# A change to a kernel

A Trainium2 kernel in raw Bass. Each change is traced through the code before it is run; then its result is given, and at the end why.

## The inputs

The reference program's inputs, by name, type and shape:

~~~text
x: float32 [12500, 48]
src: int32 [200000]
dst: int32 [200000]
edge_attr_16: float32 [200000, 16]
edge_attr_32: float32 [200000, 32]
edge_weight1: float32 [200000, 1]
L0_gnn_W1: float32 [128, 128]
L0_gnn_b1: float32 [128]
L0_gnn_W2: float32 [128, 48]
L0_gnn_b2: float32 [48]
L2_gnn_theta_w: float32 [48, 48]
L2_gnn_theta_b: float32 [48]
L2_gnn_phi_w: float32 [48, 48]
L2_gnn_phi_b: float32 [48]
L3_gnn_W1: float32 [112, 128]
L3_gnn_b1: float32 [128]
L3_gnn_W2: float32 [128, 128]
L3_gnn_b2: float32 [128]
L3_gnn_W3: float32 [128, 48]
L3_gnn_b3: float32 [48]
~~~

## The kernel

This version passes the check below. Parts that the changes do not touch are left out, as marked.

~~~python
import concourse.bass as bass
from concourse import mybir
from contextlib import ExitStack
P = 128
D = 48
TJ = 4
CHUNK = P * TJ
CH = 4
GROUP = CH * CHUNK
RING = 2 * CH
NODE_BLOCKS = 7
SEARCH_BLOCK = 256
SEARCH_STEP = 9
SEARCH_RING = 11
SEARCH_OWN = 8
# ... lines 16 to 35 stand in the diff
        self.turn = turn + k // RING
        self.n = turn * RING + k
        self.pair = self.slot // 2
        self.at_pair_start = self.slot % 2 == 0
        self.fixed = isinstance(self.n, int)
def by_chunks(stages, count):
    in_steps([(lag, lambda n, stage=stage: stage(Chunk(0, n))) for lag, stage in stages], count)
def in_steps(stages, count):
    for step in range(count + max(lag for lag, _ in stages)):
        for lag, stage in stages:
            if lag <= step < count + lag:
                stage(step - lag)
def build(nc, x_in, src_in, dst_in, dst_prev_in, ea0_in, ea3_in, bound_in, w_in,
# ... lines 49 to 56 left out
    B = N // P
    E = dst_in.shape[0]
    EC = E // P
# ... lines 60 to 62 left out
    GROUPS = E // GROUP
    TURNS = GROUPS // 2
    NCH = src_in.shape[1]
    STREAM = NCH * CHUNK // QUADS
    DUOS = -(-NCH // 2)
    HALVES = GROUPS
    NQ = B // NODE_BLOCKS
    HID = L0_W1.shape[1]
    PICKS = stream_picks(NCH)
# ... lines 72 to 75 left out
    SPAN = PICK_SPAN
    PICK_GROUPS = -(-B // SPAN)
# ... lines 78 to 89 left out
    widths = [D, D + 1, D, D]
# ... lines 91 to 101 left out
    with ctx:
# ... lines 103 to 106 left out
        def over(first, stop, name, shape, dt):
            need = mybir.dt.size(dt)
            for n in shape[1:]:
                need *= n
            assert place_of[first] + need <= place_of[stop]
            return nc.alloc_sbuf_tensor_at(name, shape, dt, offset=place_of[first], align_bytes=32)
# ... lines 113 to 124 left out
        ident = sb("ident", [P, P])
# ... lines 126 to 128 left out
        w2_0 = sb("w2_0", [P, D])
        w2_3 = sb("w2_3", [P, HID])
        w3_3 = sb("w3_3", [P, D])
# ... lines 132 to 137 left out
        b1_0 = sb("b1_0", [P, 1])
        b1_3 = sb("b1_3", [P, 1])
        b2_3 = sb("b2_3", [P, 1])
# ... lines 141 to 146 left out
        e_dst = sb("e_dst", [P, EC], i32)
        e_prev = sb("e_prev", [P, EC], i32)
        e_w = sb("e_w", [P, EC])
        e_all = sb("e_all", [P, 3 * EC])
# ... lines 151 to 153 left out
        pick_id_i = sb("pick_id_i", [P, SPAN + PICK_GROUPS], i32)
        pick_id = sb("pick_id", [P, SPAN + PICK_GROUPS])
# ... lines 156 to 170 left out
        idx = sb("idx", [P, NCH, TJ], i32)
        idx4 = e_dst[:, :].rearrange("p (n j) -> p n j", j=TJ)
        G = sb("G", [P, RING, TJ, 112])
        G4 = G[:, :, :, :].rearrange("p a b c -> p (a b c)")[:, 0:RING * TJ * WIDE]\
            .rearrange("p (a j w) -> p a j w", j=TJ, w=WIDE)
        K = sb("K", [P, RING, CHUNK])
        H1 = sb("H1", [P, 4, CHUNK])
        block_more = K[:, 0:2, :].bitcast(i32).rearrange("p a (i e) -> p (a i) e", e=SEARCH_BLOCK)
        S = sb("S", [P, 4, CHUNK])
        S_duo = S[:, :, :].rearrange("p (a i) n -> p a (i n)", a=2)
        O = sb("O", [P, RING, TJ * WIDE])
        mask_f = sb("mask_f", [P, RING // 2, 2 * CHUNK])
        mask_h = mask_f[:, :, :].bitcast(bf16)
        ex = sb("ex", [P, EC // TJ, TJ])
        R = sb("R", [P, 2, NODE_BLOCKS, WIDE])
        u = sb("u", [P, 2, NODE_BLOCKS, D])
        u2 = sb("u2", [P, 2, NODE_BLOCKS, D])
# ... lines 188 to 193 stand in the diff
        onehot = over("K", "S", "onehot", [P, PICK_RING, PICK_GROUPS, P], f32r)
        edge_onehot = [over("e_prev", "e_w", "edge_onehot0", [P, PICK_GROUPS, P], f32r),
                       over("H1", "S", "edge_onehot1", [P, PICK_GROUPS, P], f32r)]
        unchosen = over("e_halves", "pick_id_i", "unchosen", [P, NP_ALL, SPAN], f8)
        pick_i = over("K4", "H1", "pick_i", [P, 2, NP_ALL], i32)
        pick_work = over("H1", "S3", "pick_work", [P, 3, 2, NP_ALL], f32)
        pick_x, pick_s, pick_t = (pick_work[:, i, :, :] for i in range(3))
        pT_duo = ctx.enter_context(nc.psum_tensor("pT", [P, 2, CHUNK], f32))
        pT = [pT_duo[:, i, :] for i in range(2)]
        pEven = ctx.enter_context(nc.psum_tensor("pEven", [P, 2, CHUNK], f32))
        pOdd = ctx.enter_context(nc.psum_tensor("pOdd", [P, 2, CHUNK], f32))
        pRows = ctx.enter_context(nc.psum_tensor("pRows", [P, 2, CHUNK], f32))
# ... lines 206 to 214 stand in the diff
        before = pH2[0][:, 0:NODE_BLOCKS * WIDE].rearrange("p (b w) -> p b w", w=WIDE)
        span_id = pH2[0][:, NODE_BLOCKS * WIDE:NODE_BLOCKS * WIDE + PICK_GROUPS]
        edge_span_id = {l: [bank[:, SPAN * D:SPAN * D + PICK_GROUPS] for bank in edge_sum[l]] for l in (0, 3)}
        assert SPAN * D + PICK_GROUPS <= CHUNK
# ... lines 219 to 270 left out
        def per_layer(name, layers=(0, 1, 2, 3)):
            return {l: sem(f"{name}{l}") for l in layers}
# ... lines 273 to 275 left out
        MLP = (0, 3)
# ... lines 277 to 283 left out
        weighted = per_layer("weighted", (1,))
        transposed = per_layer("transposed", MLP)
        src_copied = per_layer("src_copied", MLP)
# ... lines 287 to 290 left out
        picks_marked = per_layer("picks_marked", STREAMED)
        picks_summed = per_layer("picks_summed", STREAMED)
        picks_placed = per_layer("picks_placed", (1,))
        turned_out = per_layer("turned_out", STREAMED)
        stream_mask_in = [sem(f"stream_mask_in{i}") for i in range(2)]
        dst_spread = per_layer("dst_spread", MLP)
        hidden1 = per_layer("hidden1_", MLP)
        relu1 = per_layer("relu1_", MLP)
# ... lines 299 to 304 stand in the diff
        half_stored = [sem(f"half_stored{i}") for i in range(2)]
        KROWS = {0: 128, 3: 112}
        FIRST_DUO = {1: 0, 2: 2}
        SPLIT_BEFORE = {0: 0, 1: 1, 2: 1 + NQ, 3: 2 + NQ}
        EDGE_PICKS_BEFORE = {0: 0, 3: len(EDGE_PICKS[0])}
        def edge_pick_at(l, n):
            return EDGE_PICKS[l].index(n) if n in EDGE_PICKS[l] else None
        def edge_row_count(l, i):
            return 16 * (i // 2 + 1 + (sum(k % 2 == i % 2 for k in range(len(EDGE_PICKS[0]))) if l == 3 else 0))
        def gathers_of(l, n):
            if l in MLP and n in EDGE_PICKS[l]:
                return [j for j in range(TJ) if j != PICK_COLUMN]
            picked = l in STREAMED and n in PICKS and n // 2 >= FIRST_DUO[l]
            return [j for j in range(TJ) if not (picked and j == PICK_COLUMN)]
# ... lines 319 to 324 stand in the diff
        def column(v):
            return v.rearrange("(h o) -> h o", o=1)
        def on_all(v):
            return v.rearrange("(o d) -> o d", o=1).to_broadcast([P, D])
        weight_loads = [
# ... lines 330 to 333 left out
            (w2_0[:, :], L0_W2), (w2_3[:, :], L3_W2), (w3_3[:, :], L3_W3),
            (wq[0:D, 0, 1, :], thetaT_in), (wq[D + 1:2 * D + 1, 1, 1, :], thetaT_in),
            (phi2[0:D, 0, :], phiT_in), (phi2[D + 1:2 * D + 1, 1, :], phiT_in),
            (b1_0[:, :], column(L0_b1)), (b1_3[:, :], column(L3_b1)), (b2_3[:, :], column(L3_b2)),
# ... lines 338 to 341 left out
        first_view = first_rows[0:E, :].rearrange("(n p j) d -> n p j d", p=P, j=TJ)
        block = ctx.enter_context(nc.Block())
        @block.sync
        def _(sp):
# ... lines 346 to 352 left out
            sp.dma_start(e_dst[:, :], dst_in.rearrange("(p c) -> p c", p=P)).then_inc(edges_in, 16)
            sp.dma_start(e_prev[:, :], dst_prev_in.rearrange("(p c) -> p c", p=P)).then_inc(edges_in, 16)
            sp.dma_start(pick_i[:, 0, :], pick_rows_in.rearrange("(p i) -> p i", p=P)).then_inc(pick_in, 16)
            sp.dma_start(pick_i[:, 1, :], pick_cols_in).then_inc(pick_in, 16)
            def store_h(v, q):
                sp.wait_ge(h_made[v], q + 1)
                bs = slice(q * NODE_BLOCKS, (q + 1) * NODE_BLOCKS)
                sp.dma_start(table[v].rearrange("(p b) d -> p b d", p=P)[:, bs, :],
                             h[:, bs, 0:widths[v]]).then_inc(h_stored[v], 16)
# ... lines 362 to 366 left out
            for l in range(4):
# ... lines 368 to 372 left out
                def load_masks(half, l=l):
                    if half >= HALVES:
                        return
                    if half >= 2:
                        sp.wait_ge(scanned[l], CH // 2 * (half - 1))
                    cols = CH * QUAD * TJ
                    mrow, rows = (decay_row, mask_f) if l == 1 else (restart_row, mask_h)
                    by_stream = mrow[0:QUADS * STREAM].rearrange("(a e) -> a e", a=QUADS)
                    first, stop = half * cols, min((half + 1) * cols, STREAM)
# ... lines 382 to 395 left out
                def store_half(half, l=l, rows_view=rows_view):
                    sp.wait_ge(turned_out[l], half + 1)
                    first, chunks = half % 2 * CH, range(half * CH, min((half + 1) * CH, NCH))
                    sp.dma_start(rows_view[chunks.start:chunks.stop, :, :].rearrange("c p w -> p c w"),
                                 O[:, first:first + len(chunks), 0:TJ * WIDE]).then_inc(half_stored[half % 2], 16)
                def load(c, l=l):
# ... lines 402 to 405 left out
                    pair = slice(c.slot, c.slot + 2)
                    edges = bass.ds(c.n * CHUNK, 2 * CHUNK)
                    if l in MLP:
                        if not first_turn:
                            sp.wait_ge(transposed[l], done)
                        for i in range(2):
                            sp.dma_start(G[:, c.slot + i, :, 64:112],
                                         first_view[bass.ds(c.n + i, 1), :, :, :].rearrange("o p j d -> (o p) j d"))\
                              .then_inc(first_in[c.pair], 16)
                        if not first_turn:
                            sp.wait_ge(hidden1[l], done)
                        ks = K[:, pair, :].rearrange("k c n -> k (c n)")
                        if l == 0:
                            sp.dma_start(ks[48:64, :], ea0_in[0:16, edges]).then_inc(ea_in[c.pair], 16)
                            sp.dma_start(ks[112:128, :], ea0_in[16:32, edges]).then_inc(ea_in[c.pair], 16)
                        else:
                            sp.dma_start(ks[48:64, :], ea3_in[:, edges]).then_inc(ea_in[c.pair], 16)
                    if not first_turn:
                        sp.wait_ge(scanned[l], done)
                    sp.dma_start(mask_h[:, c.pair, 0:2 * CHUNK],
# ... lines 426 to 432 stand in the diff
                            sp.wait_ge(edges_marked, EDGE_PICKS_BEFORE[l] + k - 1)
                        row = (FIRST_PICK[l] + k) * P
                        sp.dma_start(mask_f[:, 2 * (k % 2), CHUNK:CHUNK + P],
                                     pick_row[row:row + P].rearrange("(o n) -> o n", o=1).to_broadcast([P, P]))\
                          .then_inc(edge_row_in[k % 2], 16)
# ... lines 438 to 444 stand in the diff
                if l == 2:
                    sp.wait_ge(picks_marked[1], DUOS)
# ... lines 447 to 457 left out
                else:
                    by_chunks([(RING, store), (0, load), (0, load_edge_rows)], NCH)
                if l in STREAMED:
                    for half in range(2):
                        sp.wait_ge(half_stored[half], 16 * TURNS * l)
                    for a in range(QUADS - 1):
                        end_row = (NCH - 1) * CHUNK + (a + 1) * QUAD * TJ - 1
                        sp.dma_start(tail[:, a, :], prefix[l][end_row:end_row + 1, :].to_broadcast([P, WIDE]))\
                          .then_inc(tails_in, 16)
# ... lines 467 to 472 stand in the diff
                    for a in range(QUADS):
                        sp.dma_start(e_w[a * QUAD:(a + 1) * QUAD, :].rearrange("r (g p) -> r g p", p=QUAD),
                                     ex_row[a * STREAM:a * STREAM + E // QUADS].rearrange("(g r p) -> r g p", r=QUAD, p=QUAD))\
                          .then_inc(ex_in, 16)
                if l == 1:
                    for q in range(NQ):
                        sp.wait_ge(hq_copied, 4 * q + 4)
                        bs = slice(q * NODE_BLOCKS, (q + 1) * NODE_BLOCKS)
# ... lines 481 to 485 left out
            for q in range(NQ):
                sp.wait_ge(out_made, q + 1)
                bs = slice(q * NODE_BLOCKS, (q + 1) * NODE_BLOCKS)
                sp.dma_start(out.rearrange("(p b) d -> p b d", p=P)[:, bs, :], x[:, bs, :]).then_inc(out_stored, 16)
            sp.wait_ge(out_stored, 16 * NQ)
            for stored in rows_stored + half_stored:
                sp.wait_ge(stored, 16 * TURNS * 2)
# ... lines 493 to 498 left out
        def _(pool):
            pool.iota(node_id_i[:, :], pattern=[[1, B + 1]], base=-1, channel_multiplier=B).then_inc(node_id_set, 1)
            pool.iota(pick_id_i[:, 0:SPAN], pattern=[[1, SPAN]], base=0, channel_multiplier=0).then_inc(node_id_set, 1)
            pool.iota(pick_id_i[:, SPAN:SPAN + PICK_GROUPS], pattern=[[1, PICK_GROUPS]], base=0,
                      channel_multiplier=PICK_GROUPS).then_inc(node_id_set, 1)
            pool.memset(ident[:, :], 0.0).then_inc(ident_set, 1)
# ... lines 505 to 525 left out
            for l in range(4):
# ... lines 527 to 533 left out
                for n in range(NCH):
                    slot = n % RING
# ... lines 536 to 543 left out
                    if l in STREAMED and n >= RING and n % 2 == 0:
                        pool.wait_ge(scanned[l], (n - RING) // 2 + 1)
                    rows, at = (G, idx) if l in MLP else (G4, idx4)
                    for j in gathers_of(l, n):
                        pool.indirect_dma_start(rows[:, slot, j, 0:widths[l]], None, table[l],
                                                bass.IndirectOffsetOnAxis(ap=at[:, n, j:j + 1], axis=0))\
                            .then_inc(gathered[slot], 16)
# ... lines 551 to 553 left out
                if l in MLP:
                    for stored in rows_stored:
                        pool.wait_ge(stored, 16 * TURNS * layers_stored)
                else:
                    for stored in half_stored:
                        pool.wait_ge(stored, 16 * TURNS * layers_stored)
# ... lines 560 to 574 left out
        def _(act):
# ... lines 576 to 608 left out
            act.dma_start(e_w[:, :], w_in.rearrange("(p c) -> p c", p=P)).then_inc(w_edge_in, 16)
            act.wait_ge(wq_zeroed, 2)
            for part, data in weight_loads:
                act.dma_start(part, data).then_inc(weights_in, 16)
# ... lines 613 to 628 left out
            act.activation(e_max[:, :], e_w[:, :], ACT.Exp).then_inc(ex_made, 1)
# ... lines 630 to 634 left out
            def copy_hT(q):
# ... lines 636 to 638 left out
                act.activation(K[0:2 * (D + 1), q % 2, 0:CHUNK - P], pT[q % 2][0:2 * (D + 1), 0:CHUNK - P], ACT.Copy)
                act.activation(K[0:D + 1, q % 2, CHUNK - P:CHUNK], pT[q % 2][0:D + 1, CHUNK - P:CHUNK], ACT.Copy)\
                   .then_inc(hT_copied, 1)
            def copy_products(q):
                bs = slice(q * NODE_BLOCKS, (q + 1) * NODE_BLOCKS)
                for i, (first, stop) in enumerate(PAIRED):
                    act.wait_ge(hq_made, 2 * q + i + 1)
                    made = pQ[i][q % 2][:, 0:(stop - first) * 2 * D].rearrange("p (b k d) -> p b k d", k=2, d=D)
                    act.activation(hq[:, bs, :][:, first:stop, :], made[:, :, 0, :], ACT.Copy).then_inc(hq_copied, 1)
                    act.activation(h[:, q * NODE_BLOCKS + first:q * NODE_BLOCKS + stop, 0:D], made[:, :, 1, :], ACT.Copy)\
                       .then_inc(hq_copied, 1)
            for l in range(4):
                def copy_src(c, l=l):
                    act.wait_ge(transposed[l], c.n + 1)
                    if not (c.fixed and c.n < RING):
                        act.wait_ge(hidden1[l], c.n - (RING - 1))
# ... lines 655 to 663 stand in the diff
                    act.activation(H1[:, c.slot % 4, :], bank[:, :], ACT.Relu, bias=b1_3[:, :])\
# ... lines 665 to 672 stand in the diff
                    if d == 0:
                        act.wait_ge(ex_turned, 1)
                    act.wait_ge(picks_placed[l], d + 1)
                    for n in chunks_of(d):
                        for j in range(TJ):
                            picked = j not in gathers_of(l, n)
                            g = G4[:, n % RING, j, 0:D + (0 if picked else 1)]
                            last = act.activation(g, g, ACT.Copy, scale=ex[:, n, j:j + 1])
                            if picked:
# ... lines 682 to 694 stand in the diff
                    in_steps([(0, weight_rows)], DUOS)
                v = l + 1
# ... lines 697 to 711 left out
        def _(pe):
# ... lines 713 to 715 left out
            def multiply_h():
                pe.wait_ge(wq_made, 1)
                pe.wait_ge(scanned[1], DUOS)
                for q in range(NQ):
# ... lines 720 to 733 left out
                    for i, (first, stop) in enumerate(PAIRED):
                        for k in range(first, stop, 2):
                            n = min(2, stop - k)
                            last = pe.matmul(pQ[i][q % 2][:, (k - first) * 2 * D:(k - first + n) * 2 * D],
# ... lines 738 to 740 left out
                        last.then_inc(hq_made, 1)
# ... lines 742 to 745 left out
            def add_group(out, rows_of, g):
                first, stop = g * SPAN, min((g + 1) * SPAN, B)
                for part in (h_high, h_low):
                    last = pe.matmul(out[:, 0:(stop - first) * D], rows_of[:, g, :],
                                     part[:, first:stop, :].rearrange("p b d -> p (b d)"),
                                     start=False, stop=g == PICK_GROUPS - 1 and part is h_low)
                return last
# ... lines 753 to 755 left out
            def add_rows(d, g):
                for k in range(len(picks_of(d))):
                    last = add_group(pick_sum[d % 2][:, k, :], onehot[:, d % 2 * 2 + k, :, :], g)
                return last
            def sum_picks(l):
                first = FIRST_DUO[l]
                if l == 1:
                    pe.wait_ge(picks_marked[l], 2)
                    for g in range(PICK_GROUPS):
                        pe.wait_ge(split_made, SPLIT_BEFORE[l] + -(-min((g + 1) * SPAN, B) // NODE_BLOCKS))
                        for d in range(2):
                            if g == 0:
                                hide_unchosen_of(d)
                            last = add_rows(d, g)
                    last.then_inc(picks_summed[l], 2)
                    first = 2
                else:
                    pe.wait_ge(split_made, SPLIT_BEFORE[l] + 1)
                for d in range(first, DUOS):
                    pe.wait_ge(picks_marked[l], d + 1 - FIRST_DUO[l])
                    hide_unchosen_of(d)
                    for g in range(PICK_GROUPS):
                        last = add_rows(d, g)
                    last.then_inc(picks_summed[l], 1)
            for l in range(4):
# ... lines 781 to 786 left out
                def transpose_rows(c, l=l, rows_T=rows_T):
                    pe.wait_ge(gathered[c.slot], gathered_by(l, c))
                    if c.at_pair_start:
                        pe.wait_ge(first_in[c.pair], ((0 if l == 0 else TURNS) + c.turn + 1) * 32)
                    if not (c.fixed and c.n < 2):
                        pe.wait_ge(dst_spread[l], c.n - 1)
                        pe.wait_ge(src_copied[l], c.n - 1)
                    o = pT[c.slot % 2][:, :].rearrange("k (p j) -> k p j", j=TJ)
                    for j in range(TJ):
                        last = pe.transpose(o[0:rows_T, :, j], G[:, c.slot, j, 0:rows_T], ident[:, :])
                    last.then_inc(transposed[l], 1)
                def layer_1(c, l=l):
                    pe.wait_ge(src_copied[l], c.n + 1)
# ... lines 800 to 832 stand in the diff
                        if k == 0:
                            pe.wait_ge(edges_marked, EDGE_PICKS_BEFORE[l] + i + 1)
                            pe.wait_ge(split_made, SPLIT_BEFORE[l] + (1 if l == 0 else NQ))
                            hide_unchosen(out, FIRST_PICK[l] + i)
                        for g in range(PICK_GROUPS * k // steps, PICK_GROUPS * (k + 1) // steps):
# ... lines 838 to 845 stand in the diff
            own = [0]
            def link(ins):
                own[0] += 1
                ins.then_inc(vector_done, 1)
                dve.wait_ge(vector_done, own[0])
# ... lines 851 to 860 left out
            link(dve.memset(K[:, RING - 1, CHUNK - 1:CHUNK], 0.0))
            link(dve.memset(S[:, 3, CHUNK - 1:CHUNK], 0.0))
            def over_features(v):
                return v.rearrange("p (b o) -> p b o", o=1).to_broadcast([P, NODE_BLOCKS, D])
            def layernorm(v, q):
                bs = slice(q * NODE_BLOCKS, (q + 1) * NODE_BLOCKS)
# ... lines 867 to 872 left out
            def finish_norm(v, q):
# ... lines 874 to 877 left out
                dve.scalar_tensor_tensor(h[:, bs, 0:D], u[:, s, :, :], 0.0, over_features(ns[:, s, 3, :]),
                                         ALU.max, ALU.mult).then_inc(h_made[v], 1)
# ... lines 880 to 903 left out
            for g in range(STEPS):
# ... lines 905 to 913 left out
                if g == STEPS - 1:
                    dve.wait_ge(edges_in, 32)
                    link(dve.tensor_tensor(e_start[:, :], e_dst[:, :], e_prev[:, :], ALU.not_equal))
                    dve.tensor_scalar(e_half[:, :], e_start[:, :], -1.0, 1.0, ALU.mult, ALU.add).then_inc(same_made, 1)
                    dve.tensor_scalar(e_half2[:, :], e_start[:, :], -BIG, None, ALU.mult).then_inc(same_made, 1)
# ... lines 919 to 950 left out
            dve.tensor_scalar(minus_big[:, :], ident[:, :], -BIG, None, ALU.mult).then_inc(ident_done, 1)
# ... lines 952 to 967 left out
            dve.scalar_tensor_tensor(pick_s[:, 0, :], pick_s[:, 0, :], float(PICK_GROUPS), pick_t[:, 0, :],
                                     ALU.mult, ALU.add).then_inc(pick_made, 1)
# ... lines 970 to 989 left out
            dve.tensor_tensor(e_tmp[:, :], e_w[:, :], e_max[:, :], ALU.subtract).then_inc(ex_arg_made, 1)
# ... lines 991 to 993 left out
            dve.tensor_scalar(e_w[:, :], e_w[:, :], 0.0, None, ALU.min).then_inc(ex_arg_made, 1)
            dve.wait_ge(ex_made, 2)
            link(dve.tensor_scalar(e_start[:, :], e_start[:, :], -1.0, 1.0, ALU.mult, ALU.add))
            dve.tensor_tensor(e_max[:, :], e_max[:, :], e_start[:, :], ALU.mult).then_inc(decay_made, 1)
# ... lines 998 to 1000 left out
            for l in range(4):
                def mask_of(c, rows):
                    k = c.slot % 2
                    return mask_h[rows, c.pair, k * CHUNK:(k + 1) * CHUNK]
                def spread_dst(c, l=l):
                    if c.at_pair_start:
                        dve.wait_ge(mask_in[c.pair], ((0 if l == 0 else TURNS) + c.turn + 1) * 16)
                    dve.wait_ge(transposed[l], c.n + 1)
                    if not (c.fixed and c.n == 0):
                        dve.wait_ge(dst_spread[l], c.n)
                    if not (c.fixed and c.n < RING):
                        dve.wait_ge(hidden1[l], c.n - (RING - 1))
                    r = slice(64, 64 + D)
                    dve.tensor_tensor_scan(K[r, c.slot, :], mask_of(c, r), pT[c.slot % 2][r, :],
                                           K[r, (c.slot - 1) % RING, CHUNK - 1:CHUNK], ALU.mult, ALU.add)\
                       .then_inc(dst_spread[l], 1)
                def place_edge_pick(c, l=l):
                    i = edge_pick_at(l, c.n + RING)
                    if i is None:
                        return
                    dve.wait_ge(edges_summed, EDGE_PICKS_BEFORE[l] + i + 1)
                    out = edge_sum[l][i % len(edge_sum[l])]
# ... lines 1023 to 1029 stand in the diff
                    row = mask_f[:, 2 * (i % 2), CHUNK:CHUNK + P]
                    dve.tensor_tensor(edge_onehot[i % len(edge_sum[l])][:, :, :],
                                      row.rearrange("p (o n) -> p o n", o=1).to_broadcast([P, PICK_GROUPS, P]),
                                      edge_span_id[l][i % len(edge_sum[l])].rearrange("p (g o) -> p g o", o=1)
# ... lines 1034 to 1048 stand in the diff
                def by_row(v):
                    return v.rearrange("q (j b f) -> q b j f", j=TJ, f=QUAD)
                def mark_picks(d, l=l):
                    if d >= DUOS:
                        return
                    turn = (DUOS // PICK_RING if l == 2 else 0) + d // PICK_RING
                    if l == 2 and d % PICK_RING < FIRST_DUO[2]:
                        turn -= 1
                    dve.wait_ge(pick_row_in[d % PICK_RING], (turn + 1) * 16)
                    k = len(picks_of(d))
                    row = mask_f[:, d % PICK_RING, CHUNK:CHUNK + k * P].rearrange("p (k o n) -> p k o n", k=k, o=1)
                    dve.tensor_tensor(onehot[:, d % 2 * 2:d % 2 * 2 + k, :, :],
                                      row.to_broadcast([P, k, PICK_GROUPS, P]),
                                      span_id.rearrange("p (k g o) -> p k g o", k=1, o=1)
                                      .to_broadcast([P, k, PICK_GROUPS, P]), ALU.is_equal).then_inc(picks_marked[l], 1)
                def place_picks(d, l=l):
# ... lines 1065 to 1068 left out
                    k, slot = len(picks), PICKS[picks[0]] % RING
                    last = dve.tensor_reduce(G4[:, slot:slot + k, PICK_COLUMN, 0:D],
                                             pick_sum[d % 2][:, 0:k, 0:SPAN * D]
                                             .rearrange("p k (b d) -> p k d b", d=D), AX, ALU.max)
                    if l == 1:
                        last.then_inc(picks_placed[l], 1)
# ... lines 1075 to 1078 left out
                def turn_in(d, l=l):
# ... lines 1080 to 1084 left out
                    for i in range(len(chunks_of(d))):
                        last = dve.transpose(by_half(pT[d % 2][:, :], i),
# ... lines 1087 to 1089 left out
                def scan_streams(d, l=l):
                    half = d // 2
                    if d % 2 == 0:
                        dve.wait_ge(stream_mask_in[half % 2], ((l - 1) * TURNS + half // 2 + 1) * 16)
                    cols = 2 * QUAD * TJ
                    mask = (mask_f if l == 1 else mask_h)[:, 2 * (half % 2), d % 2 * cols:(d % 2 + 1) * cols]
                    op0, op1 = (ALU.add, ALU.max) if l == 2 else (ALU.mult, ALU.add)
                    for fb in range(2):
                        at = slice(fb * cols, (fb + 1) * cols)
                        last = dve.tensor_tensor_scan(S_duo[:, d % 2, at], mask, pT[d % 2][:, at],
                                                      S_duo[:, (d - 1) % 2, at.stop - 1:at.stop], op0, op1)
                    last.then_inc(scanned[l], 1)
                def turn_out(d, l=l):
                    dve.wait_ge(scanned[l], d + 1)
                    if d % 2 == 0 and d >= 4:
                        dve.wait_ge(half_stored[d // 2 % 2], ((l - 1) * TURNS + d // 4) * 16)
                    for i in range(len(chunks_of(d))):
                        last = dve.transpose(by_row(O[:, (2 * d + i) % RING, 0:W4]), by_half(S_duo[:, d % 2, 0:CHUNK], i))
                    if d % 2 == 1:
                        last.then_inc(turned_out[l], 1)
# ... lines 1110 to 1112 left out
                        mark_picks(d + 2)
                if l == 3:
                    dve.wait_ge(picks_summed[2], DUOS - FIRST_DUO[2])
# ... lines 1116 to 1121 stand in the diff
                    dve.wait_ge(h_made[0], NQ)
                    split_rows(slice(0, B))
                if l == 2:
# ... lines 1125 to 1130 left out
                    dve.wait_ge(hq_stored, 16 * NQ)
                    dve.tensor_tensor(h_low[:, :, :], hq[:, :, :], h_high[:, :, :].bitcast(f32), ALU.subtract)\
                       .then_inc(split_made, 1)
# ... lines 1134 to 1143 stand in the diff
                    in_steps(stages, DUOS)
                if l == 0:
                    dve.wait_ge(transposed[0], NCH)
                    dve.wait_ge(hidden1[0], NCH)
                    dve.wait_ge(pick_stored, 16)
                    link(dve.tensor_copy(span_id, pick_id[:, SPAN:SPAN + PICK_GROUPS]))
# ... lines 1150 to 1153 left out
                    dve.transpose(ex[:, :, :].rearrange("p n j -> p (n j)"), e_w[:, :]).then_inc(ex_turned, 1)
                if l in STREAMED:
                    dve.wait_ge(tails_in, 16 * (QUADS - 1) * l)
                    link(dve.tensor_copy(carried[:, 0, :], tail[:, 0, :]))
                    for a in range(1, QUADS - 1):
                        at = tail[:, a, D + a:D + a + 1]
                        if l == 2:
                            link(dve.tensor_scalar(tail_gap[:, a - 1:a], at, -1.0, BIG, ALU.add, ALU.mult))
                            at = tail_gap[:, a - 1:a]
                        op0, op1 = (ALU.add, ALU.max) if l == 2 else (ALU.mult, ALU.add)
# ... lines 1164 to 1178 left out
                for q in range(NQ + 1):
# ... lines 1180 to 1185 left out
                    rows = R[:, s, :, 0:D]
# ... lines 1187 to 1229 left out
def kernel(**inputs):
# ... lines 1231 to 1246 left out
    chunks = -(-edges // CHUNK)
# ... lines 1248 to 1280 left out
~~~

## The check

Each version is built for the chip and then run in the instruction-level simulator with its race detector on. The run must end, and the outputs must be finite and agree with the reference within bounds. A version can fail by a data race, a semaphore race, a deadlock, NaN or inf, wrong values, a read of memory that it has not written, or a refusal by the build. The simulator fills memory that was never written with NaN and refuses most reads of bytes that still belong to an earlier tile.

## Change 1, to the kernel above

~~~diff
--- before.py
+++ after.py
@@ -16,20 +16,24 @@
 WIDE = 64
 QUAD = 32
 QUADS = P // QUAD
+HIGH = 64
 PICK_SPAN = 10
 PICK_SLOTS = (1, 2, 3, 5, 6, 7)
 PICK_EXTRA = RING + 4
 PICK_COLUMN = TJ - 1
 PICK_RING = 4
-EDGE_PICK_CYCLE = {0: 3, 3: 6}
-EDGE_PICK_LAG = {0: 5, 3: 6}
+EDGE_PICK_CYCLE = {0: (7, (0, 2, 4)), 3: (4, (0,))}
+EDGE_PICK_LAG = 4
+EDGE_PICK_STEPS = 2
 SCATTER_AT = 6
 ROUND = 1.5 * 2.0 ** 23
 BIG = 3.0e38
 def stream_picks(chunks):
     return [n for n in range(chunks) if n % RING in PICK_SLOTS or n % (2 * RING) == PICK_EXTRA]
 def edge_picks(l, chunks):
-    return list(range(RING + EDGE_PICK_LAG[l], chunks, EDGE_PICK_CYCLE[l]))
+    cycle, places = EDGE_PICK_CYCLE[l]
+    first = RING + EDGE_PICK_LAG
+    return [n for n in range(first, chunks) if (n - first) % cycle in places]
 class Chunk:
     def __init__(self, turn, k):
         self.slot = k % RING
@@ -188,6 +192,8 @@
         ns = sb("ns", [P, 2, 6, NODE_BLOCKS])
         place_of["K4"] = place_of["K"] + 4 * 4 * CHUNK
         place_of["S3"] = place_of["S"] + 3 * 4 * CHUNK
+        acc = over("e_w", "e_all", "acc", [P, 3, CHUNK], f32)
+        carried_row = over("pick_id_i", "pick_id", "carried_row", [P, 1], f32)
         h_high = over("e_all", "e_halves", "h_high", [P, B, D], f32r)
         h_low = over("bound_i", "idx", "h_low", [P, B, D], f32r)
         hq = over("bound_i", "idx", "hq", [P, B, D], f32)
@@ -206,9 +212,12 @@
         pH1 = [pEven[:, 0, :], pOdd[:, 0, :]]
         pH2 = [pEven[:, 1, :], pOdd[:, 1, :]]
         pO = [pRows[:, i, :] for i in range(2)]
-        rows_bank = {0: pO, 3: [pO[0]]}
         pick_sum = [pRows, pOdd]
-        edge_sum = {0: [pH2[1], pH2[0]], 3: [pO[1]]}
+        first_bank = {0: pH1, 3: [pH1[0]]}
+        second_bank = pH2[0]
+        edge_sum = {0: [pH2[1], pH2[0]], 3: [pH2[1], pH1[1]]}
+        turned_rows, timed_rows = pO
+        TURN = HIGH + D
         pQ = [pO, [pH1[1], pH2[1]]]
         PAIRED = ((0, 4), (4, NODE_BLOCKS))
         carried = pH1[0][:, 0:(QUADS - 1) * WIDE].rearrange("p (a w) -> p a w", w=WIDE)
@@ -299,6 +308,7 @@
         hidden2 = per_layer("hidden2_", (3,))
         relu2 = per_layer("relu2_", (3,))
         scanned = per_layer("scanned")
+        rows_timed = per_layer("rows_timed", MLP)
         rows_made = per_layer("rows_made", MLP)
         rows_copied = per_layer("rows_copied", MLP)
         rows_stored = per_pair("rows_stored")
@@ -319,6 +329,8 @@
         def gathered_by(l, c):
             before_l = sum(len(gathers_of(k, n)) for k in range(l) for n in range(c.slot, NCH, RING))
             return 16 * (before_l + sum(len(gathers_of(l, n)) for n in range(c.slot, c.n + 1, RING)))
+        def ends_pair(c):
+            return not c.at_pair_start or c.n + 1 == NCH
         def block_of(c):
             slot = c % SEARCH_RING
             return block_dst[:, slot, :] if slot < SEARCH_OWN else block_more[:, slot - SEARCH_OWN, :]
@@ -426,7 +438,7 @@
                                  same_row[edges].rearrange("(o n) -> o n", o=1).to_broadcast([P, 2 * CHUNK]))\
                       .then_inc(mask_in[c.pair], 16)
                 def load_edge_rows(c, l=l):
-                    i = edge_pick_at(l, c.n + RING + EDGE_PICK_LAG[l] - 2)
+                    i = edge_pick_at(l, c.n + RING + EDGE_PICK_LAG - 2)
                     first = range(2) if c.n == 0 else []
                     for k in [*first, *([i] if i is not None and i >= 2 else [])]:
                         if k >= 2:
@@ -438,7 +450,7 @@
                 def store(c, l=l, rows_view=rows_view):
                     if c.at_pair_start and c.n + 1 < NCH:
                         return
-                    sp.wait_ge(rows_copied[l], c.n + 1)
+                    sp.wait_ge(rows_copied[l], c.n // 2 + 1)
                     W, first = TJ * D, c.slot // 2 * 2
                     sp.dma_start(rows_view[c.n // 2 * 2:c.n + 1, :, :].rearrange("c p w -> p c w"),
                                  O[:, first:c.slot + 1, 0:W]).then_inc(rows_stored[c.pair], 16)
@@ -467,6 +479,7 @@
                 if l == 0:
                     sp.wait_ge(pick_stored, 16)
                     sp.wait_ge(scanned[0], NCH)
+                    sp.wait_ge(rows_made[0], -(-NCH // 2))
                     for d in range(PICK_RING):
                         load_pick_rows(d, 1)
                     sp.wait_ge(ex_stored, 32)
@@ -655,9 +668,11 @@
                     act.activation(K[0:D, c.slot, :], pT[c.slot % 2][0:D, :], ACT.Copy).then_inc(src_copied[l], 1)
                 def relu_1(c, l=l):
                     act.wait_ge(hidden1[l], c.n + 1)
-                    bank = pH1[c.slot % 2]
+                    bank = first_bank[l][c.n % len(first_bank[l])]
                     if l == 0:
-                        act.activation(bank[:, :], bank[:, :], ACT.Relu, bias=b1_0[:, :]).then_inc(relu1[l], 1)
+                        if c.n >= 4:
+                            act.wait_ge(rows_timed[l], c.n - 3)
+                        act.activation(S[:, c.slot % 4, :], bank[:, :], ACT.Relu, bias=b1_0[:, :]).then_inc(relu1[l], 1)
                         return
                     if not (c.fixed and c.n < 4):
                         act.wait_ge(hidden2[l], c.n - 3)
@@ -665,8 +680,10 @@
                        .then_inc(relu1[l], 1)
                 def relu_2(c, l=l):
                     act.wait_ge(hidden2[l], c.n + 1)
-                    bank = pH2[c.slot % 2]
-                    act.activation(bank[:, :], bank[:, :], ACT.Relu, bias=b2_3[:, :]).then_inc(relu2[l], 1)
+                    if c.n >= 4:
+                        act.wait_ge(rows_timed[l], c.n - 3)
+                    act.activation(S[:, c.slot % 4, :], second_bank[:, :], ACT.Relu, bias=b2_3[:, :])\
+                       .then_inc(relu2[l], 1)
                 def weight_rows(d, l=l):
                     for n in chunks_of(d):
                         act.wait_ge(gathered[n % RING], gathered_by(l, Chunk(0, n)))
@@ -682,13 +699,20 @@
                                 last = act.activation(G4[:, n % RING, j, D:D + 1], ex[:, n, j:j + 1], ACT.Copy)
                     last.then_inc(weighted[l], 1)
                 def copy_rows(c, l=l):
-                    act.wait_ge(rows_made[l], c.n + 1)
-                    if c.at_pair_start and not (c.fixed and c.n < RING):
-                        act.wait_ge(rows_stored[c.pair], ((0 if l == 0 else TURNS) + c.turn) * 16)
-                    W = TJ * widths[l]
-                    act.activation(O[:, c.slot, 0:W], rows_bank[l][c.n % len(rows_bank[l])][:, 0:W], ACT.Copy).then_inc(rows_copied[l], 1)
-                stages = {0: [(0, copy_src), (1, relu_1), (3, copy_rows)],
-                          3: [(0, copy_src), (1, relu_1), (3, copy_rows), (1, relu_2)]}
+                    if not ends_pair(c):
+                        return
+                    first, turn = c.n // 2 * 2, c.turn
+                    act.wait_ge(rows_made[l], c.n // 2 + 1)
+                    if first >= RING:
+                        act.wait_ge(rows_stored[c.pair], ((0 if l == 0 else TURNS) + turn) * 16)
+                    for n in range(first, c.n + 1):
+                        at = n % 2 * HIGH
+                        last = act.activation(O[:, n % RING, 0:TJ * D].rearrange("p (j d) -> p j d", d=D),
+                                              turned_rows[:, 0:TJ * TURN].rearrange("p (j w) -> p j w", w=TURN)
+                                              [:, :, at:at + D], ACT.Copy)
+                    last.then_inc(rows_copied[l], 1)
+                stages = {0: [(0, copy_src), (1, relu_1), (4, copy_rows)],
+                          3: [(0, copy_src), (1, relu_1), (4, copy_rows), (1, relu_2)]}
                 if l in MLP:
                     by_chunks(stages[l], NCH)
                 elif l == 1:
@@ -800,33 +824,40 @@
                     pe.wait_ge(dst_spread[l], c.n + 1)
                     if c.at_pair_start:
                         pe.wait_ge(ea_in[c.pair], (c.turn + 1) * 32 if l == 0 else TURNS * 32 + (c.turn + 1) * 16)
-                    if not (c.fixed and c.n < 2):
-                        pe.wait_ge(relu1[l] if l == 3 else scanned[l], c.n - 1)
+                    if c.n >= len(first_bank[l]):
+                        pe.wait_ge(relu1[l], c.n - len(first_bank[l]) + 1)
                     k = KROWS[l]
                     w = w1_0 if l == 0 else w1_3
-                    pe.matmul(pH1[c.slot % 2][:, :], w[0:k, :], K[0:k, c.slot, :], start=True, stop=True)\
+                    pe.matmul(first_bank[l][c.n % len(first_bank[l])][:, :], w[0:k, :], K[0:k, c.slot, :], start=True, stop=True)\
                       .then_inc(hidden1[l], 1)
                 def layer_2(c, l=l):
                     pe.wait_ge(relu1[l], c.n + 1)
-                    if not (c.fixed and c.n < 2):
+                    if c.n >= 1:
+                        pe.wait_ge(relu2[l], c.n)
+                    pe.matmul(second_bank[:, :], w2_3[:, :], H1[:, c.slot % 4, :], start=True, stop=True)\
+                      .then_inc(hidden2[l], 1)
+                def time_rows(c, l=l):
+                    pe.wait_ge((relu1 if l == 0 else relu2)[l], c.n + 1)
+                    if c.n >= 2:
                         pe.wait_ge(scanned[l], c.n - 1)
-                    pe.matmul(pH2[c.slot % 2][:, :], w2_3[:, :], H1[:, c.slot % 4, :], start=True, stop=True)\
-                      .then_inc(hidden2[l], 1)
-                def make_rows(c, l=l):
+                    at = c.n % 2 * HIGH
+                    pe.matmul(timed_rows[at:at + D, :], (w2_0 if l == 0 else w3_3)[:, :], S[:, c.slot % 4, :],
+                              start=True, stop=True).then_inc(rows_timed[l], 1)
+                def turn_rows(c, l=l):
+                    if not ends_pair(c):
+                        return
+                    pair = c.n // 2
                     pe.wait_ge(scanned[l], c.n + 1)
-                    banks = len(rows_bank[l])
-                    if c.n >= banks:
-                        pe.wait_ge(rows_copied[l], c.n - banks + 1)
-                    w = widths[l]
-                    s = S[:, c.slot % 4, :].rearrange("k (p j) -> k p j", j=TJ)
+                    if pair >= 1:
+                        pe.wait_ge(rows_copied[l], pair)
+                    rows = acc[0:TURN, pair % 3, :].rearrange("k (p j) -> k p j", j=TJ)
                     for j in range(TJ):
-                        o = rows_bank[l][c.n % len(rows_bank[l])][:, j * w:(j + 1) * w]
-                        last = pe.matmul(o, s[:, :, j], (w2_0 if l == 0 else w3_3)[:, :], start=True, stop=True)
+                        last = pe.transpose(turned_rows[:, j * TURN:(j + 1) * TURN], rows[:, :, j], ident[0:TURN, 0:TURN])
                     last.then_inc(rows_made[l], 1)
                 def sum_edge_pick(c, l=l):
-                    steps = min(EDGE_PICK_CYCLE[l], EDGE_PICK_LAG[l] - 2)
+                    steps = EDGE_PICK_STEPS
                     for k in range(steps):
-                        i = edge_pick_at(l, c.n + RING + EDGE_PICK_LAG[l] - 2 - k)
+                        i = edge_pick_at(l, c.n + RING + EDGE_PICK_LAG - 2 - k)
                         if i is None:
                             continue
                         out = edge_sum[l][i % len(edge_sum[l])]
@@ -838,8 +869,9 @@
                             last = add_group(out, edge_onehot[i % len(edge_sum[l])], g)
                         if k == steps - 1:
                             last.then_inc(edges_summed, 1)
-                stages = {0: [(0, transpose_rows), (1, layer_1), (3, make_rows), (0, sum_edge_pick)],
-                          3: [(0, transpose_rows), (1, layer_1), (3, make_rows), (1, layer_2), (0, sum_edge_pick)]}[l]
+                stages = {0: [(0, transpose_rows), (1, layer_1), (2, time_rows), (4, turn_rows), (0, sum_edge_pick)],
+                          3: [(0, transpose_rows), (1, layer_1), (2, time_rows), (4, turn_rows), (1, layer_2),
+                              (0, sum_edge_pick)]}[l]
                 by_chunks(stages, NCH)
         @block.vector
         def _(dve):
@@ -1023,7 +1055,7 @@
                     dve.tensor_reduce(G[:, c.slot, PICK_COLUMN, 0:D],
                                       out[:, 0:SPAN * D].rearrange("p (b d) -> p d b", d=D), AX, ALU.max)
                 def mark_edge_pick(c, l=l):
-                    i = edge_pick_at(l, c.n + RING + EDGE_PICK_LAG[l])
+                    i = edge_pick_at(l, c.n + RING + EDGE_PICK_LAG)
                     if i is None:
                         return
                     dve.wait_ge(edge_row_in[i % 2], edge_row_count(l, i))
@@ -1034,15 +1066,19 @@
                                       .to_broadcast([P, PICK_GROUPS, P]),
                                       ALU.is_equal).then_inc(edges_marked, 1)
                 def scan(c, l=l):
-                    dve.wait_ge((relu1 if l == 0 else relu2)[l], c.n + 1)
-                    if not (c.fixed and c.n == 0):
+                    dve.wait_ge(rows_timed[l], c.n + 1)
+                    if c.at_pair_start and c.n >= 6:
+                        dve.wait_ge(rows_made[l], c.n // 2 - 2)
+                    at, pair = c.n % 2 * HIGH, c.n // 2
+                    r = slice(at, at + D)
+                    carry_in = 0.0
+                    if c.n >= 1:
                         dve.wait_ge(scanned[l], c.n)
-                    if not (c.fixed and c.n < 4):
-                        dve.wait_ge(rows_made[l], c.n - 3)
-                    data = (pH1 if l == 0 else pH2)[c.slot % 2][:, :]
-                    dve.tensor_tensor_scan(S[:, c.slot % 4, :], mask_of(c, slice(0, P)), data,
-                                           S[:, (c.slot - 1) % 4, CHUNK - 1:CHUNK], ALU.mult, ALU.add)\
-                       .then_inc(scanned[l], 1)
+                        of = HIGH - at
+                        link(dve.tensor_copy(carried_row[r, :],
+                                             acc[of:of + D, (c.n - 1) // 2 % 3, CHUNK - 1:CHUNK]))
+                        carry_in = carried_row[r, :]
+                    dve.tensor_tensor_scan(acc[r, pair % 3, :], mask_of(c, r), timed_rows[r, :], carry_in, ALU.mult, ALU.add).then_inc(scanned[l], 1)
                 W4 = TJ * WIDE
                 def by_half(v, i):
                     return v.rearrange("q (f n j e) -> q f n j e", n=2, j=TJ, e=QUAD)[:, :, i, :, :]
@@ -1116,6 +1152,8 @@
                     link(dve.memset(K[64:64 + D, RING - 1, CHUNK - 1:CHUNK], 0.0))
                     for ids in edge_span_id[3]:
                         link(dve.tensor_copy(ids, pick_id[:, SPAN:SPAN + PICK_GROUPS]))
+                if l in MLP:
+                    link(dve.memset(acc[32:HIGH, :, :].rearrange("p a n -> p (a n)"), 0.0))
                 if l == 0:
                     dve.wait_ge(ex_stored, 32)
                     dve.wait_ge(pick_stored, 16)
@@ -1134,10 +1172,10 @@
                 if l in STREAMED:
                     link(dve.memset(S_duo[:, 1, 2 * P - 1:2 * P], 0.0 if l == 1 else -BIG))
                     link(dve.tensor_copy(S_duo[:, 1, 4 * P - 1:4 * P], seed[:, l - 1:l]))
-                stages = {0: [(0, spread_dst), (0, place_edge_pick), (0, mark_edge_pick), (2, scan)],
+                stages = {0: [(0, spread_dst), (0, place_edge_pick), (0, mark_edge_pick), (3, scan)],
                           1: [(2, turn_out), (0, turn_in), (0, place_next), (1, scan_streams), (0, mark_next)],
                           2: [(2, turn_out), (0, turn_in), (0, place_next), (1, scan_streams), (0, mark_next)],
-                          3: [(0, spread_dst), (0, place_edge_pick), (0, mark_edge_pick), (2, scan)]}[l]
+                          3: [(0, spread_dst), (0, place_edge_pick), (0, mark_edge_pick), (3, scan)]}[l]
                 if l in MLP:
                     by_chunks(stages, NCH)
                 else:
~~~

### Trace

1. Hunks in order.
 - Constants: `HIGH = 64`; edge picks get `(7, (0, 2, 4))` for layer 0 and `(4, (0,))` for layer 3; the lag is 4 and there are two summing steps.
 - Buffers: `acc` [P,3,512] f32 over `e_w`; `carried_row` [P,1] over `pick_id_i`.
 - PSUM: layer 3 has one first bank, `pH1[0]`, and `second_bank = pH2[0]`. `edge_sum[3]` grows from `[pO[1]]` to `[pH2[1], pH1[1]]`. `turned_rows` and `timed_rows` are the two `pO` banks.
 - Semaphores: `rows_timed`; `rows_made` and `rows_copied` now count pairs.
 - SP: `load_edge_rows` lag, `store` wait, and a `rows_made[0]` wait before `e_w` is reloaded.
 - ACT: `relu_1` (layer 0) and `relu_2` write S; `copy_rows` works by pairs.
 - PE: `time_rows` and `turn_rows` replace `make_rows`.
 - DVE: `scan` goes into `acc`; a memset of `acc[32:64]`; scan lag 3.

2. `acc` against `e_w`. Its size is 6144 B per partition, and the assertion in `over` needs 4*EC to reach that; the exact value of EC is not printed. Liveness: ACT's read `act.activation(e_max, e_w, Exp)` is covered by `dve.wait_ge(ex_made, 2)` before the memset. Whatever `ex_stored` reads is in omitted lines. The reload of `e_w` after layer 0 waits `scanned[0]` NCH and `rows_made[0]` ceil(NCH/2), so both the scans and the transposes of `acc` are finished.

3. Rows 48..63 of `acc`. `turn_rows` reads 0:112; scans write 0:48 and 64:112. The memset covers 32..63, and rows 32..47 are rewritten by each even scan. No unwritten row remains in a full pair. For an odd last chunk, rows 64:112 hold an older pair or former `e_w` data.

4. `timed_rows`. Chunk n even lands on partitions 0..47, odd on 64..111, both legal start partitions for a 48-wide output. `time_rows(n)` waits `scanned >= n-1`, so chunk n-2 has been read. PE may write chunk n while DVE reads n-1 in the same bank, but in quadrants {0,1} against {2,3}; the Trainium skill's PSUM page says different quadrants of one bank may be accessed together.

5. `turned_rows`: 4*112 = 448 of 512 columns. Pair 1 waits `rows_copied >= 1`, the copy of pair 0. `scan(6)` reuses `acc` slot 0 and waits `rows_made >= 1`. The carry copy is linked before the scan. These close.

6. Does the new lag order deadlock? At step s, PE `turn_rows(s-4)` needs DVE's scan of s-4 at DVE step s-1, which needs `time_rows(s-4)` at PE step s-2. ACT `copy_rows(s-4)` needs PE step s. In layer 3, `time_rows(s-2)` needs `relu_2(s-2)` at ACT step s-1, behind `copy_rows(s-5)`, which needs PE step s-1. These waits point backward or to a same-step item earlier in PE's order. No cycle shows here.

7. S in layer 0. `pick_work` lies over H1 and may reach S slots. ACT's first write to S needs `hidden1` 1, which needs `dst_spread` 1, issued after `dve.wait_ge(pick_stored, 16)`. S slot reuse: `relu_1(4)` waits `rows_timed >= 1`. Closed.

8. Edge pick timing. Pick p is marked at DVE step p-12, summed at PE steps p-10 and p-9, placed at p-8. Layer 0 picks are 12, 14, 16, 19, 21, 23. Pick 16 (i=2) is marked at step 4, in the same step where pick 12 is placed; `place_edge_pick` stands before `mark_edge_pick`, so its bank and one-hot buffer are free. In layer 3, picks are 12, 16, 20, eight chunks between users of one buffer. SP loads a later row at step p-10; its `store` and `load` waits reach back to about step p-14 and do not need the mark at p-12.

9. Which one-hot buffer does each pick use? Both `mark_edge_pick` and `sum_edge_pick` index `edge_onehot[i % len(edge_sum[l])]`. Before the change, layer 3 had one sum bank, so the index was always 0: the buffer over `e_prev`. Now `len(edge_sum[3])` is 2, so i = 1 (pick 16) takes `edge_onehot[1]`. That is still `over("H1", "S", "edge_onehot1", ...)`, starting at H1's first byte. Its size is PICK_GROUPS*512 B; one group already lies in H1 slot 0, and five or more reach past that 2048 B slot.

10. Is H1 live in layer 3? Yes. `act.activation(H1[:, c.slot % 4, :], bank[:, :], ACT.Relu, bias=b1_3[:, :])` writes it and `layer_2` reads `H1[:, c.slot % 4, :]`. In layer 0 `relu_1` goes to S and `layer_2` is not staged, so the alias is harmless only there.

11. Does any wait separate them? DVE marks pick 16 at step 4, before `scan(1)`. Its waits are `edge_row_in[1]` and the spread's waits: `transposed`, `dst_spread`, `mask_in`. The last scan before it is chunk 0. ACT's `relu_1(4)` writes H1 slot 0 after `hidden1 >= 5` and `hidden2 >= 1`. `hidden1` 5 needs `dst_spread` 5, which DVE increments just before the mark, so the increment does not cover the mark. Nothing orders that mark's write with ACT's write.

12. The later read is exposed too. PE reads `edge_onehot[1]` for pick 16 at steps 6 and 7, after `edges_marked`. ACT's `relu_1(4)` at its step 5, and `relu_1(8)` later, wait on neither `edges_summed` nor anything else about the one-hot. In turn `layer_2(4)` may read bytes that DVE has overwritten. A schedule that met no conflict would still have one value overwrite the other.

13. The build has no visible reason to refuse: both are fixed-offset tensors and the `over` assertion passes as before. The other added edge banks, `pH2[1]` and `pH1[1]`, are not used by `first_bank[3]` or `second_bank`.

14. Weighing. Steps 9 to 12 give an unordered overlap of DVE and ACT writes in H1 during layer 3 whenever it has a second edge pick (NCH above 16). The race detector should meet it before the output comparison would show wrong values. Remaining doubt is the `acc` space in step 2. The forecast is a data race.

Verdict before the run: it fails with a data race (chance of passing: 4 in 100).

### Result

The version read memory that it had not written, or went out of bounds.

~~~text
RuntimeError: Attempt to read data for sbuf tensor edge_onehot1_56 (id: 79) accessed memory that's potentially conflicting with
  - H1 (line 110, 
~~~

## Trying a fix

Step 9 found it: the message's `edge_onehot1_56` (id 79) is `edge_onehot[1]`, which layer 3 now selects, and `H1` is the live buffer beneath it. The text is cut after "line 110,". Layer 3 must keep to `edge_onehot[0]`, while both its sum banks stay.

~~~diff
--- before.py
+++ after.py
@@ -867,5 +867,5 @@
                             hide_unchosen(out, FIRST_PICK[l] + i)
                         for g in range(PICK_GROUPS * k // steps, PICK_GROUPS * (k + 1) // steps):
-                            last = add_group(out, edge_onehot[i % len(edge_sum[l])], g)
+                            last = add_group(out, edge_onehot[i % 2 if l == 0 else 0], g)
                         if k == steps - 1:
                             last.then_inc(edges_summed, 1)
@@ -1061,5 +1061,5 @@
                     dve.wait_ge(edge_row_in[i % 2], edge_row_count(l, i))
                     row = mask_f[:, 2 * (i % 2), CHUNK:CHUNK + P]
-                    dve.tensor_tensor(edge_onehot[i % len(edge_sum[l])][:, :, :],
+                    dve.tensor_tensor(edge_onehot[i % 2 if l == 0 else 0][:, :, :],
                                       row.rearrange("p (o n) -> p o n", o=1).to_broadcast([P, PICK_GROUPS, P]),
                                       edge_span_id[l][i % len(edge_sum[l])].rearrange("p (g o) -> p g o", o=1)
~~~

Layer 3 no longer touches `edge_onehot1`. With one buffer, pick 16 is marked at DVE step 4 after `place_edge_pick` has waited for pick 12's `edges_summed`, whose last increment comes at PE step 3, so reuse is ordered and adds no wait. Later picks repeat the spacing of four. What remains is a fault that the first hid, in the new paired rows near the end of layer 3, or in left-out lines. Chance of passing: 85 in 100.

The patched version passed the check.

The run confirms that, with `edge_onehot[0]` alone in layer 3, nothing else in the change fails the check; the patched version was not run on a chip. The patch cures the fault. It gives up the second one-hot buffer in layer 3, which this spacing does not use: `place_edge_pick` already waits for the previous sum before each mark. Layer 3 picks less than four chunks apart would break that order, so `EDGE_PICK_CYCLE[3]` now carries it.

## Why change 1 failed

The rule that decides is in the check: most reads through one tensor are refused when the bytes still belong to another. The overlap alone is not refused: layer 0 of the patched version reads `edge_onehot[1]` and passes, since nothing writes H1 there. The likely reader is PE's `add_group` for pick 16; the message does not print the instruction.

Before the change the one-entry list `edge_sum[3]` protected these lines: the index was always 0 in layer 3.

By the code a chip is harmed too: ACT and DVE overwrite each other's values with no wait, so `layer_2` or the sum can read wrong numbers (not run).

The trace in hindsight. Steps 9 to 12 reached the cause; step 14 went wrong: "The race detector should meet it before the output comparison would show wrong values." It weighed only a race and wrong values. The stated check also "refuses most reads of bytes that still belong to an earlier tile", and step 12 describes just such a read by PE, yet never asked which check it trips.

Step 12's "A schedule that met no conflict" hid this too. PE sums pick 16 at its steps 6 and 7, each time after `layer_2` of the same step has waited for ACT's `relu_1` of chunk 5 and then 6, so a read through one name after a write through the other is met on ordinary schedules. Step 12 is also wrong to name `relu_1(8)` against that read: it waits `hidden1` 9, which PE posts at its step 9, behind both sums.

Step 11's list of the mark's waits leaves one out: `place_edge_pick` for pick 12 stands before the mark at step 4 and waits `edges_summed`. That wait covers PE's sum of pick 12, not ACT's `relu_1(4)`, so the missing order stands; it is also what lets the patched version reuse one buffer. The space doubt over `acc` is settled by the patched version, which keeps that line and builds.

To carry over. When a change lengthens a list whose length also indexes buffers laid over others, check in each layer which tensor owns those bytes; where an engine reads through one name bytes that were last written through the other, expect the refused read, and where no wait orders the accesses a race too.
